# A change to a kernel

A Trainium2 kernel in raw Bass. Each change is traced through the code before it is run; then its result is given, and at the end why.

## The inputs

From the reference program:

~~~python
kernel_name = 'mk_gps_d2_gnn_r16_9a1049'
~~~

The reference program's inputs, by name, type and shape:

~~~text
x: float32 [3125, 256]
src: int32 [100000]
dst: int32 [100000]
edge_attr_128: float32 [100000, 128]
edge_type_8: int32 [100000]
node_type_4: int32 [3125]
L0_gnn_Wn: float32 [256, 256]
L0_gnn_bn: float32 [256]
L0_gnn_We: float32 [256, 128]
L0_gnn_be: float32 [256]
L0_gnn_attn: float32 [1, 1, 256]
L0_mix_w_qkv: float32 [768, 256, 5]
L0_mix_bn_gamma: float32 [768]
L0_mix_bn_beta: float32 [768]
L0_mix_w_dw: float32 [768, 1, 5]
L0_mix_w_pw: float32 [768, 32, 1]
L0_mix_w_res: float32 [256, 512, 1]
L0_mix_b_res: float32 [256]
L0_ffn_gate_w: float32 [256, 16]
L0_ffn_gate_b: float32 [16]
L0_ffn_w1: float32 [16, 256, 512]
L0_ffn_b1: float32 [16, 512]
L0_ffn_w2: float32 [16, 512, 256]
L0_ffn_b2: float32 [16, 256]
L0_ffn_gamma: float32 [256]
L0_ffn_beta: float32 [256]
L1_gnn_k_linears: float32 [4, 256, 256]
L1_gnn_q_linears: float32 [4, 256, 256]
L1_gnn_v_linears: float32 [4, 256, 256]
L1_gnn_a_linears: float32 [4, 256, 256]
L1_gnn_relation_att: float32 [8, 4, 64, 64]
L1_gnn_relation_msg: float32 [8, 4, 64, 64]
L1_gnn_relation_pri: float32 [8, 4]
L1_gnn_skip: float32 [4]
L1_mix_w_norm1: float32 [256]
L1_mix_w_qkv: float32 [256, 768]
L1_mix_w_out: float32 [256, 256]
L1_mix_b_out: float32 [256]
L1_mix_w_norm2: float32 [256]
L1_ffn_Wg: float32 [256, 8]
L1_ffn_bg: float32 [8]
L1_ffn_W1: float32 [8, 256, 512]
L1_ffn_b1: float32 [8, 512]
L1_ffn_W2: float32 [8, 512, 256]
L1_ffn_b2: float32 [8, 256]
~~~

## The kernel

This version passes the check below. Parts that the changes do not touch are left out, as marked.

~~~python
from contextlib import ExitStack
import math
import numpy as np
import concourse.bass as bass
from concourse import mybir
F32 = mybir.dt.float32
I32 = mybir.dt.int32
U32 = mybir.dt.uint32
BF16 = mybir.dt.bfloat16
I16 = mybir.dt.int16
ALU = mybir.AluOpType
ACT = mybir.ActivationFunctionType
X_AX = mybir.AxisListType.X
N = 3125
P = 125
NT = 25
D = 256
# ... lines 18 to 23 left out
BS = 4
# ... lines 25 to 27 left out
CH_DF, CH_DB, CH_CA, CH_CB, CH_OH, CHW = 0, 4 * CB + 4, 8 * CB + 8, 9 * CB + 8, 10 * CB + 8, 10 * CB + 8 + 2 * P
WROW = 2052
MS = (2 * N + 16 * 127) // 128 * 128
NTS = (N + 4 * 127) // 128
# ... lines 32 to 38 stand in the diff
T0 = float(0.5 * math.log((1.0 + MX) / (1.0 - MX)))
BLK = [(500 * b, min(500, N - 500 * b)) for b in range(7)]
HALF = [(250 * b, min(250, N - 250 * b)) for b in range(13)]
GRP = [range(g, g + 5) for g in range(0, NT, 5)]
class Engine:
    def __init__(self, engine, done):
        self.engine, self.done, self.n, self.seen = engine, done, 0, {}
    def wait_ge(self, *marks):
        for m in marks:
            if isinstance(m, list):
                self.wait_ge(*m)
            elif m is not None and self.seen.get(id(m[0]), 0) < m[1]:
                self.seen[id(m[0])] = m[1]
                self.engine.wait_ge(*m)
    def then_inc(self, inst):
        self.n += 1
        inst.then_inc(self.done, 1)
        return (self.done, self.n)
# ... lines 57 to 62 left out
    def then_inc(self, inst):
        self.n += 16
        inst.then_inc(self.landed, 16)
        return (self.landed, self.n)
# ... lines 67 to 69 left out
def build(nc, I, out):
    ctx = ExitStack()
    with ctx:
        def sem(name):
            return ctx.enter_context(nc.semaphore(name))
        vec, act, ten, gps, syn = nc.vector, nc.scalar, nc.tensor, nc.gpsimd, nc.sync
        V, A, T, G, S = (Engine(e, sem(s)) for e, s in ((vec, "vector_done"), (act, "scalar_done"), (ten, "tensor_done"),
                                                        (gps, "gpsimd_done"), (syn, "sync_done")))
# ... lines 78 to 85 left out
        at = {}
# ... lines 87 to 107 left out
        def alternate(first, second, lead):
            live = [first, second]
# ... lines 110 to 123 left out
        bank = [ctx.enter_context(nc.psum_tensor(f"bank{i}", [128, 512], F32)) for i in range(8)]
# ... lines 125 to 127 left out
            def get(self, *dims, parts=128, dt=None):
                n = int(np.prod(dims))
                v = mem[0:parts, self.at:self.at + n]
                self.at += n
                assert self.at <= WIDE, self.at
                if dt is not None:
                    v = v.bitcast(dt)
                if len(dims) == 2:
                    v = v.rearrange("p (a b) -> p a b", b=dims[1])
                if len(dims) == 3:
                    v = v.rearrange("p (a b c) -> p a b c", b=dims[1], c=dims[2])
                return v
# ... lines 140 to 168 left out
        ident = top.get(128)
# ... lines 170 to 185 left out
        X = top.get(NT, D, parts=P)
# ... lines 187 to 193 left out
        def vector_ln_begin(g, src, eps):
            a, b = g[0], g[-1] + 1
            for t in g:
                V.then_inc(vec.bn_stats(st[:, t, :], src[:, t, :]))
# ... lines 198 to 214 left out
        HQ = s2.get(2, N)
        Wc = s2.get(2, 768)
# ... lines 217 to 229 left out
        def tables():
# ... lines 231 to 245 left out
            first = s1.get(1, parts=NT - 1)
# ... lines 247 to 263 left out
            def sync_():
# ... lines 265 to 267 left out
                at["ident", 0] = load_ident.then_inc(syn.dma_start(ident, I["c_ident"]))
# ... lines 269 to 308 left out
            def scalar_():
# ... lines 310 to 314 left out
                load_w.then_inc(act.dma_start(Wc, I["w_qkv"].rearrange("(k p) o -> p k o", p=128)))
# ... lines 316 to 324 left out
            def tensor_():
# ... lines 326 to 330 left out
                for kc in range(2):
                    tm = ten.matmul(bank[6][:, 1:2], attnCB[:, kc, :], WeB[:, kc, 128:129], start=kc == 0, stop=kc == 1)
                at["wB", 0] = T.then_inc(tm)
                T.wait_ge((yield "const", 0))
                def turn(t):
                    T.wait_ge((yield "xn", t), (yield "xT", t - 3))
                    for k in range(2):
                        tp = ten.transpose(bank[t % 3][:, k * P:(k + 1) * P], XNb[t % 3][:, 128 * k:128 * k + 128], ident[0:P, 0:P])
                    at["turned", t] = T.then_inc(tp)
                def turn_steps(i):
# ... lines 341 to 343 left out
                    for w, of in enumerate((etF, dlF, srcF)):
                        tp = ten.transpose(bank[6 + i % 2][:, 128 * w:128 * w + n], of[0:n, k, 128 * c:128 * c + 128], ident[0:n, 0:n])
                    at["step turned", i] = T.then_inc(tp)
                yield from turn(0)
                for t in range(NT):
                    if t + 1 < NT:
                        yield from turn(t + 1)
                    T.wait_ge((yield "xT", t), (yield "added", t - 3))
                    for k in range(2):
                        tm = ten.matmul(bank[3 + t % 3][0:P, 0:D], XTb[t % 3][:, k, :], WnT[:, k, :], start=k == 0, stop=k == 1)
                    at["table", t] = T.then_inc(tm)
                    if 8 <= t < 16:
                        yield from turn_steps(t - 8)
            def vector_():
# ... lines 358 to 364 left out
                V.then_inc(vec.tensor_reduce(first, last, X_AX, ALU.add))
                V.wait_ge(V.now)
                V.then_inc(vec.scalar_tensor_tensor(first, first, 1.0, pid[0:NT - 1, :], ALU.add, ALU.add))
                V.wait_ge(V.now)
                at["reached", 0] = V.then_inc(vec.tensor_scalar(reached, gs[0:NT - 1, :], first[:, 0:1], None, ALU.is_ge))
# ... lines 370 to 375 left out
                V.wait_ge((yield "ident", 0), V.now)
# ... lines 377 to 380 left out
                for k in range(2):
                    n = min(128, NS - 128 * k)
                    for w, of in ((0, TI), (1, JV)):
                        V.then_inc(vec.tensor_tensor_reduce(junk[:, 0:n], of[:, 128 * k:128 * k + n], ident[:, 0:n], 1.0, 0.0,
# ... lines 385 to 410 left out
                def norm(t):
# ... lines 412 to 462 left out
                yield from norm(0)
                yield from norm(1)
                for t in range(NT):
                    if t + 2 < NT:
                        yield from norm(t + 2)
                    hp = HPb[t % 4]
                    V.wait_ge((yield "table", t), (yield "row stored", t - 4))
                    at["added", t] = V.then_inc(vec.tensor_tensor(hp[:, 0:D], bank[3 + t % 3][0:P, 0:D], bnB[0:P, :], ALU.add))
# ... lines 471 to 484 left out
        def tensor_slots(hot, NE):
            ten.matmul(bank[3][0:P, 0:NT * NE], tri[0:P, 0:P], hot, start=True, stop=True)
            return T.then_inc(ten.matmul(bank[4][0:P, 0:NT * NE], ones[0:P, 0:P], hot, start=True, stop=True))
# ... lines 488 to 523 left out
        load_eat = [dma(f"load_eat{i}") for i in range(EAF)]
        load_first_mask, load_first_chain, load_first_hots = (dma(s) for s in ("load_first_mask", "load_first_chain", "load_first_hots"))
        gathered_row = [dma(f"gathered_row{i}") for i in range(KVF)]
        Y = mem[0:P, BASE:BASE + NT * D].rearrange("p (t d) -> p t d", d=D)
        def first_graph():
            LAG = 8
            own = Arena(OWN)
            ring = [own.get(4, HW) for _ in range(KVF)]
            ea = [own.get(4, 128) for _ in range(EAF)]
            Mb = [own.get(4, P) for _ in range(2)]
# ... lines 534 to 543 left out
            zl = own.get(128)
            fw = own.get(128)
            mx = own.get(128)
            eT = own.get(128)
# ... lines 548 to 554 stand in the diff
                def features(g):
                    S.wait_ge((yield "logits", g - EAF))
                    t = syn.value_load(REG[0:1, 1, g:g + 1], min_val=0, max_val=NTI - 1)
                    at["ea", g] = load_eat[g % EAF].then_inc(
                        syn.dma_start(ea[g % EAF].rearrange("p i e -> p (i e)"), I["eat"][bass.ds(t, 1), :, :].rearrange("a p e -> (a p) e")))
# ... lines 560 to 582 left out
            def gpsimd_graph():
                for g in range(NS):
                    G.wait_ge((yield "weighted sums", g - KVF))
                    for c in range(4):
                        token = gathered_row[g % KVF].then_inc(indirect(ring[g % KVF][:, c, :], None, hp_d, SI[:, g, c:c + 1]))
                    at["gathered", g] = token
                    yield
            def tensor_graph():
                def logits(g):
# ... lines 592 to 598 left out
                    for i in range(4):
                        for k in range(2):
                            ten.matmul(links[32 * (s + k):32 * (s + k) + 32, 0:128], Wpad[:, 31 - i:63 - i], ea[(g + k) % EAF][:, i, :],
                                       start=i == 0, stop=False)
                    for k in range(2):
                        at["logits", g + k] = T.then_inc(
                            ten.matmul(links[32 * (s + k):32 * (s + k) + 4, 0:128], ring[(g + k) % KVF][:, :, D + 1], ident,
                                       start=False, stop=True))
                def turn_ends(n):
                    T.wait_ge((yield "scanned", n), (yield "ratio out", n - 1))
                    ten.transpose(links[0:1, 128:256], mx[:, 0:1], ident)
                    at["ends", n] = T.then_inc(ten.transpose(links[0:1, 256:384], mx[:, 127:128], ident))
                def columns(n):
                    T.wait_ge((yield "carries", n))
                    at["columns", n] = T.then_inc(ten.matmul(links[:, 384:386], carried, ident[0:33, 0:33:32], start=True, stop=True))
                def turn_back(n):
                    T.wait_ge((yield "exp", n))
                    ten.transpose(links[:, 128:256], eT, ident)
# ... lines 617 to 625 stand in the diff
                    chained = 0 <= n < NB
                    if 2 <= g <= NS and g % 2 == 0:
                        yield from logits(g - 2)
                    if chained and s == 1:
# ... lines 630 to 638 left out
            def scalar_graph():
                for g in range(NS + LAG):
# ... lines 641 to 645 left out
                    if s == 0 and 0 <= n - 1 < NB:
                        A.wait_ge((yield "weights", n - 1), (yield "weighted", BS * (n - 3) + BS - 1), (yield "added", BS * (n - 3)))
                        act.activation(ex[(n - 1) % 2], used(links[:, 128:256]), ACT.Copy)
                        at["ex", n - 1] = at["ratio out", n - 1] = A.then_inc(act.activation(Rv[(n - 1) % 2], links[0:P, 386:387], ACT.Copy))
                    k = g - LAG
                    if 0 <= k < NS:
                        A.wait_ge((yield "ex", k // BS), (yield "logits", k))
                        for i in range(4):
                            w = act.activation(ring[k % KVF][:, i, 0:D + 1], ring[k % KVF][:, i, 0:D + 1], ACT.Identity,
                                               scale=ex[k // BS % 2][:, k % BS, i:i + 1])
                        at["weighted", k] = A.then_inc(w)
                    yield
                    if s == 0 and 0 <= n < NB:
                        A.wait_ge((yield "logits", BS * n + BS - 1), (yield "shifted", n - 1))
                        at["logit rows", n] = A.then_inc(act.activation(zl, links[:, 0:128], ACT.Identity, bias=beC))
                    yield
            def vector_graph():
# ... lines 663 to 669 left out
                def carry(n):
                    V.then_inc(vec.tensor_copy(lf[:, 0:1], sf[:, CB:CB + 1]))
                    V.wait_ge((yield "ends", n), (yield "chain", n))
                    vec.tensor_copy(steps(lf[:, 1:CB + 1]), used(links[0:1, 256:384]))
                    V.then_inc(vec.tensor_copy(steps(lb[:, 0:CB]), used(links[0:1, 128:256])))
# ... lines 675 to 683 left out
                def shift(n):
                    V.wait_ge((yield "columns", n))
                    V.then_inc(vec.tensor_copy(cols, links[:, 384:386]))
# ... lines 687 to 692 left out
                def one_hot(g):
                    V.wait_ge((yield "summed", g - 2))
                    at["one-hot", g] = V.then_inc(vec.tensor_tensor(Mb[g % 2], bc(iota[:, 0:P], 1, 4), bc(DL0[:, g, :], 2, P), ALU.is_equal))
                def add(g):
                    V.wait_ge((yield "summed", g), (yield "added", g - 1), (yield "ex", g // BS))
# ... lines 698 to 706 stand in the diff
                    V.then_inc(vec.memset(v, 0.0))
                V.wait_ge(V.now)
                at["chain ones", 0] = V.then_inc(vec.memset(ratio[32:33, :], 1.0))
                for g in range(NS + LAG + 2):
# ... lines 711 to 717 left out
                    if s < 3 and 0 <= n < NB:
                        yield from (scan, carry, shift)[s](n)
                    yield
            TB = [own.get(6, 250) for _ in range(2)]
# ... lines 722 to 728 stand in the diff
            bsc = own.get(6)
            bbi = own.get(6)
            wres = own.get(4, D)
            brB = own.get(D)
            wdwC = own.get(6)
            ss3, ss4, f3, f4, n4 = sm
            FX = X
# ... lines 736 to 742 left out
            def vector_prepare():
# ... lines 744 to 753 left out
                vector_slots(b, 4, NTS, tauI, (yield "typed sums", 0))
# ... lines 755 to 775 left out
            def scalar_mixer():
# ... lines 777 to 788 left out
                at["row norm", 0] = A.then_inc(act.activation(ss, ss, ACT.Sqrt))
# ... lines 790 to 810 left out
                at["final norm", 0] = A.then_inc(act.activation(ss3, ss3, ACT.Sqrt))
                for m in range(NT):
                    A.wait_ge((yield "res", m), A.now)
                    A.then_inc(act.activation(junk, FX[:, m, :], ACT.Square, accum_out=ss4[:, m:m + 1]))
                yield
                A.wait_ge(A.now)
                at["out norm", 0] = A.then_inc(act.activation(ss4, ss4, ACT.Sqrt))
                A.wait_ge((yield "out norm floor", 0))
                at["tanh", 0] = A.then_inc(act.activation(f4, n4, ACT.Tanh))
                yield
            def tensor_mixer():
                yield
                for t in range(NT):
                    T.wait_ge((yield "h0", t), (yield "h0 out", t - 3))
                    for k in range(2):
                        tp = ten.transpose(bank[2 + t % 3][:, k * P:(k + 1) * P], H0b[t % 3][:, 128 * k:128 * k + 128], ident[0:P, 0:P])
                    at["h0 turned", t] = T.then_inc(tp)
                    yield
                T.wait_ge((yield "types", 0))
                at["typed sums", 0] = tensor_slots(mk, 4)
                T.wait_ge((yield "h0 out", NT - 1), (yield "prepared", 0))
                k = 0
                for oc in range(6):
                    for b, (l0, n) in enumerate(BLK):
                        T.wait_ge((yield "conv out", k - 6))
                        for q in range(2):
                            tm = ten.matmul(bank[2 + k % 6][:, 0:n], Wc[:, q, 128 * oc:128 * oc + 128], HQ[:, q, l0:l0 + n],
                                            start=q == 0, stop=q == 1)
                        at["conv", k] = T.then_inc(tm)
                        k += 1
                        yield
                T.wait_ge((yield "conv out", 41))
                yield
                yield from alternate(tensor_blocks(0), tensor_blocks(1), 13)
                yield
                yield
            def vector_mixer():
# ... lines 848 to 850 left out
                V.wait_ge((yield "row norm", 0))
# ... lines 852 to 887 left out
                for t in range(NT):
                    V.wait_ge((yield "h0 turned", t))
                    at["h0 out", t] = V.then_inc(vec.tensor_copy(HQ[:, :, P * t:P * t + P],
                                                                 bank[2 + t % 3][:, 0:2 * P].rearrange("p (k n) -> p k n", k=2)))
                    yield
                yield from vector_prepare()
                k = 0
                for oc in range(6):
                    V.wait_ge(V.now)
                    for b, (l0, n) in enumerate(BLK):
                        V.wait_ge((yield "conv", k))
                        at["conv out", k] = V.then_inc(vec.bn_stats(bst[:, b, :], bank[2 + k % 6][:, 0:n]))
                        k += 1
                        yield
                    c1, c2 = bsc[:, oc:oc + 1], bbi[:, oc:oc + 1]
                    V.wait_ge(V.now)
                    V.then_inc(vec.bn_aggr(bmv[:, oc, :], bst))
                    V.wait_ge(V.now)
                    at["variance", oc] = V.then_inc(vec.tensor_scalar(c1, bmv[:, oc, 1:2], 1e-5, None, ALU.add))
# ... lines 907 to 913 left out
                    at["batch norm", oc] = V.then_inc(vec.tensor_tensor(c2, bnb[:, oc:oc + 1], c2, ALU.subtract))
# ... lines 915 to 919 left out
                V.wait_ge((yield "final norm", 0))
                V.then_inc(vec.tensor_scalar(ss3, ss3, 1e-15, None, ALU.max))
                V.wait_ge(V.now)
                V.then_inc(vec.reciprocal(f3, ss3))
                V.wait_ge(V.now)
                V.then_inc(vec.scalar_tensor_tensor(f3, ss3, T0, f3, ALU.min, ALU.mult))
                V.wait_ge(V.now)
                for m in range(NT):
                    at["res", m] = V.then_inc(vec.scalar_tensor_tensor(FX[:, m, :], FX[:, m, :], f3[:, m:m + 1], brB[0:P, :],
                                                                       ALU.mult, ALU.add))
                yield
                V.wait_ge((yield "out norm", 0))
                at["out norm floor", 0] = V.then_inc(vec.tensor_scalar(n4, ss4, 1e-15, None, ALU.max))
# ... lines 933 to 936 left out
                V.wait_ge(V.now, *late)
                for m in range(NT):
                    V.then_inc(vec.scalar_tensor_tensor(X[:, m, :], FX[:, m, :], f4[:, m:m + 1], XL[:, m, :], ALU.mult, ALU.add))
# ... lines 940 to 948 stand in the diff
                    l0, n = HALF[b]
                    tb = TB[z][:, :, 0:n]
                    A.wait_ge((yield "final", z, f - 1))
                    f += n // P
                    for oc in range(7):
                        if oc < 6:
                            A.wait_ge((yield "block conv", z, 6 * m + oc))
                            at["block relu", z, 6 * m + oc] = A.then_inc(act.activation(
                                tb[:, oc, :], bank[PAIR[z][oc % 2]][:, 0:n], ACT.Relu, bias=bbi[:, oc:oc + 1], scale=bsc[:, oc:oc + 1]))
                        if oc:
                            A.wait_ge(at["block relu", z, 6 * m + oc - 1])
                            at["square", z, 12 * m + oc - 1] = A.then_inc(act.activation(SB[:, oc - 1, 0:n], tb[:, oc - 1, :], ACT.Square))
# ... lines 961 to 963 left out
                    A.wait_ge((yield "norm sum", z, 2 * m), (yield "block out", z, m - 1))
                    at["block norm", z, 2 * m] = A.then_inc(act.activation(nb[0][:, 0:n], psn[:, 0:n], ACT.Sqrt))
                    for _ in range(3):
                        yield
                    for oc in range(6):
                        A.wait_ge((yield "pointwise out", z, 6 * m + oc))
                        at["square", z, 12 * m + 6 + oc] = A.then_inc(
                            act.activation(RD[:, oc, 0:n], bank[PAIR[z][oc % 2]][:, 0:n], ACT.Square))
# ... lines 972 to 974 left out
                    A.wait_ge((yield "norm sum", z, 2 * m + 1))
                    at["block norm", z, 2 * m + 1] = A.then_inc(act.activation(nb[0][:, 0:n], psn[:, 0:n], ACT.Sqrt))
                    for _ in range(16):
                        yield
                    for q in range(4):
                        A.wait_ge((yield "attended", z, 4 * m + q))
                        at["attended square", z, 4 * m + q] = A.then_inc(
                            act.activation(RD[:, q, 0:n], attended(tb, SB, n)[q], ACT.Square))
# ... lines 983 to 985 left out
                        yield
                    m += 1
                    yield
# ... lines 989 to 995 stand in the diff
                    l0, n = HALF[b]
                    tb = TB[z][:, :, 0:n]
                    T.wait_ge((yield "attended", z, 4 * m - 1), (yield "final out", z, f - 1))
                    for oc in range(6):
                        T.wait_ge((yield "block relu", z, 6 * m + oc - 2 if oc >= 2 else -1))
                        for q in range(2):
                            tm = ten.matmul(bank[PAIR[z][oc % 2]][:, 0:n], Wc[:, q, 128 * oc:128 * oc + 128], HQ[:, q, l0:l0 + n],
                                            start=q == 0, stop=q == 1)
                        at["block conv", z, 6 * m + oc] = T.then_inc(tm)
                        yield
                    for _ in range(2):
                        yield
                    T.wait_ge((yield "squares", z, 2 * m))
# ... lines 1009 to 1016 stand in the diff
                                  (yield "pointwise out", z, 6 * m + oc - 2 if oc >= 2 else -1))
                        at["pointwise sum", z, 6 * m + oc] = T.then_inc(
                            ten.matmul(ps[:, 0:n], Wd[:, oc, :], tb[:, oc, :], start=True, stop=True))
                        yield
# ... lines 1021 to 1042 stand in the diff
                        f += 1
                        yield
# ... lines 1045 to 1051 stand in the diff
                    V.wait_ge(norm)
                    V.then_inc(vec.tensor_scalar(nb[0][:, 0:n], nb[0][:, 0:n], 1e-15, None, ALU.max))
                    V.wait_ge(V.now)
                    V.then_inc(vec.reciprocal(nb[1][:, 0:n], nb[0][:, 0:n]))
                    V.wait_ge(V.now)
                    V.then_inc(vec.scalar_tensor_tensor(nb[1][:, 0:n], nb[0][:, 0:n], T0, nb[1][:, 0:n], ALU.min, ALU.mult))
# ... lines 1058 to 1060 left out
                for b in WHICH[z]:
                    l0, n = HALF[b]
# ... lines 1063 to 1065 left out
                    V.wait_ge((yield "square", z, 12 * m + 5), (yield "final", z, f - 1))
                    at["squares", z, 2 * m] = over_channels(nb[1], SB[:, :, 0:n], n)
                    for _ in range(3):
                        yield
# ... lines 1070 to 1078 stand in the diff
                        V.wait_ge((yield "pointwise sum", z, 6 * m + oc))
                        at["pointwise out", z, 6 * m + oc] = V.then_inc(
                            vec.tensor_scalar(SB[:, oc, 0:n], ps[:, 0:n], 0.0, None, ALU.max) if oc < 4 else
# ... lines 1082 to 1088 stand in the diff
                    V.wait_ge((yield "norm sum", z, 2 * m + 1))
                    factor(n, (yield "block norm", z, 2 * m + 1))
                    f2, g2 = nb[1][:, 0:n], nb[0][:, 0:n]
                    V.then_inc(vec.tensor_tensor(g2, f2, f2, ALU.mult))
                    V.wait_ge(V.now)
                    for v, r_, q in ((tb[:, 4:6, :], RD[:, 0:2, 0:n], tb[:, 0:2, :]), (SB[:, 4:6, 0:n], RD[:, 2:4, 0:n], SB[:, 0:2, 0:n])):
# ... lines 1095 to 1111 left out
                        at["block out", z, m] = V.then_inc(vec.tensor_tensor(v, v, q, ALU.mult))
                        yield
                    V.wait_ge(V.now)
                    vs = attended(tb, SB, n)
                    for q in range(4):
                        V.wait_ge((yield "heads", z, 4 * m + q))
                        at["attended", z, 4 * m + q] = V.then_inc(
                            vec.tensor_tensor(vs[q], vs[q], bank[PAIR[z][q % 2]][:, 0:n], ALU.mult))
                        yield
                    yield
                    V.wait_ge((yield "attended square", z, 4 * m + 3))
                    at["attended squares", z, m] = over_channels(nb[1], RD[:, 0:4, 0:n], n)
                    yield
# ... lines 1125 to 1133 stand in the diff
                    if m == len(WHICH[z]):
                        at["blocks done", z] = V.now
                    yield
            turns = 645
# ... lines 1138 to 1147 left out
        def experts(low, mid, high, NE, y, base, wall, b2, gw, gb, func, weighted, before, finish):
# ... lines 1149 to 1184 left out
            def scalar_():
# ... lines 1186 to 1188 left out
                A.wait_ge((yield "sums read", 0 if before is not no_sums else -1))
# ... lines 1190 to 1194 left out
                if weighted:
                    A.wait_ge((yield "gap", 0))
                    at["gap exp", 0] = A.then_inc(act.activation(wb, wb, ACT.Exp))
                for s in range(nsl):
                    A.wait_ge((yield "first", s), (yield "second", s - 2))
# ... lines 1200 to 1205 left out
            def tensor_():
                def turn_y(t):
                    T.wait_ge((yield "y", t if before is not no_sums else -1), (yield "yT", t - 2))
                    for k in range(2):
                        tp = ten.transpose(bank[t % 2][:, k * P:(k + 1) * P], y[:, t, 128 * k:128 * k + 128], ident[0:P, 0:P])
                    at["y turned", t] = T.then_inc(tp)
                yield from turn_y(0)
                for t in range(NT):
# ... lines 1214 to 1216 left out
                    for k in range(2):
                        tm = ten.matmul(bank[2 + t // 5][0:P, NE * (t % 5):NE * (t % 5) + NE], yTb[t % 3][:, k, :], gwc[:, k, :],
                                        start=k == 0, stop=k == 1)
                    at["logits", t] = T.then_inc(tm)
                T.wait_ge((yield "chosen", 4))
                at["group sums", 0] = tensor_slots(cm.rearrange("p t e -> p e t"), NE)
                for c in range(10):
                    T.wait_ge((yield "row places", c), (yield "tile places", c))
                    for i in range(5):
                        tm = ten.matmul(bank[5][:, 0:nsl], row[c % 2][:, i, :], tile[c % 2][:, i, :], start=c + i == 0, stop=c == 9 and i == 4)
                    at["numbers", c] = T.then_inc(tm)
                def turn(s):
                    T.wait_ge((yield "slot rows", s), (yield "xT", s - 2))
                    for k in range(2):
                        tp = ten.transpose(bank[s % 2][:, 128 * k:128 * k + 128], xb[s % 4][:, 128 * k:128 * k + 128], ident)
                    at["turned", s] = T.then_inc(tp)
                def second(s):
                    T.wait_ge((yield "hidden", s), (yield "slot out", s - 3), (yield "number out", 0))
                    for c in range(4):
                        tm = ten.matmul(bank[5 + s % 3][:, 0:D], hTb[s % 2][:, c, :], wbuf[s % 4][:, 1024 + D * c:1024 + D * c + D],
                                        start=c == 0, stop=c == 3)
                    at["second", s] = T.then_inc(tm)
                yield from turn(0)
                for s in range(nsl):
# ... lines 1241 to 1244 left out
                    for c in range(4):
                        for q in range(2):
                            tm = ten.matmul(b[:, 128 * c:128 * c + 128], w[:, 512 * q + 128 * c:512 * q + 128 * c + 128],
                                            xTb[s % 2][:, q, :], start=q == 0, stop=q == 1)
                    at["first", s] = T.then_inc(tm)
# ... lines 1250 to 1253 left out
            def vector_():
# ... lines 1255 to 1259 left out
                at["numbers one", 0] = V.then_inc(vec.tensor_scalar(nidF, nidF, 1.0, None, ALU.add))
# ... lines 1261 to 1278 left out
                vector_slots(sb, NE, nsl, esI[0:P, :], (yield "group sums", 0))
# ... lines 1280 to 1303 left out
                if weighted:
# ... lines 1305 to 1315 left out
                if weighted:
# ... lines 1317 to 1322 left out
                def copy_x(s):
                    V.wait_ge((yield "turned", s), (yield "first", s - 2))
# ... lines 1325 to 1340 left out
                for t in range(NT):
                    pair = gb_[t % 4]
                    V.wait_ge((yield "pair", t))
                    for k, wk in ((0, wa), (1, wb)):
                        if weighted:
# ... lines 1346 to 1431 left out
        def first_sums(who):
# ... lines 1433 to 1437 left out
            if who == "scalar":
                for k, g in enumerate(GRP):
                    A.wait_ge((yield "sums variance", k))
                    at["sums deviation", k] = scalar_ln_root(g)
                    if k:
                        A.wait_ge((yield "sums normal", k - 1))
                        for t in GRP[k - 1]:
                            at["y", t] = scalar_ln_end(t, Y, X)
                A.wait_ge((yield "sums normal", 4))
                for t in GRP[4]:
                    at["y", t] = scalar_ln_end(t, Y, X)
            if who == "vector":
# ... lines 1450 to 1453 left out
                for k, g in enumerate(GRP):
# ... lines 1455 to 1457 left out
                    for m in g:
                        at["sums read", 0] = V.then_inc(vec.tensor_tensor(X[:, m, :], X[:, m, :], acc0[0:P, m, 0:D], ALU.add))
                    V.wait_ge(V.now)
                    at["sums variance", k] = vector_ln_begin(g, X, 1e-5)
                    if k:
                        V.wait_ge((yield "sums deviation", k - 1))
                        at["sums normal", k - 1] = vector_ln_end(GRP[k - 1])
                V.wait_ge((yield "sums deviation", 4))
                at["sums normal", 4] = vector_ln_end(GRP[4])
        def first_finish(who, k=None):
# ... lines 1468 to 1483 left out
            if who == "scalar":
                for k, g in enumerate(GRP):
                    A.wait_ge((yield "first variance", k))
# ... lines 1487 to 1496 left out
            def second_norm(k):
                a, b = GRP[k][0], GRP[k][-1] + 1
                V.wait_ge((yield "first deviation", k))
# ... lines 1500 to 1537 left out
        def relations():
# ... lines 1539 to 1554 left out
            def tensor_():
# ... lines 1556 to 1560 left out
                def typed(s):
                    T.wait_ge((yield "xT", s), (yield "kv", s - 1), (yield "q rest", s - 1))
                    tau = ten.value_load(tauI[0:1, s:s + 1], min_val=0, max_val=3)
                    for m, ps, done in ((0, bank[1][:, 0:D], None), (2, bank[1][:, D:2 * D], "kv raw"), (1, bank[2][:, 0:D], "q raw")):
                        for k in range(2):
                            tm = ten.matmul(ps, XTb[s % 2][:, k, :], LWv[m][:, k, bass.ds(tau, 1), :].rearrange("p a n -> p (a n)"),
                                            start=k == 0, stop=k == 1)
                        if done:
                            at[done, s] = T.then_inc(tm)
# ... lines 1570 to 1574 left out
                def relate(s):
                    T.wait_ge((yield "kvT", s), (yield "scaled relations", 0))
# ... lines 1577 to 1630 left out
            def vector_():
# ... lines 1632 to 1635 left out
                for hc in range(2):
                    v = RA[0][:, hc, :].rearrange("p (r i d) -> p r i d", r=8, i=2)
                    at["scaled relations", 0] = V.then_inc(vec.tensor_tensor(
# ... lines 1639 to 1699 left out
            def scalar_mixer():
# ... lines 1701 to 1711 left out
                A.wait_ge((yield "mean square", 0))
# ... lines 1713 to 1730 left out
                for i in range(NT + 1):
# ... lines 1732 to 1738 left out
                    if i:
                        A.wait_ge((yield "h", i - 1), (A.done, A.n - 1))
                        at["h square", i - 1] = A.then_inc(act.activation(jk[i % 2], HM[:, i - 1, :], ACT.Square, accum_out=sso[:, i - 1:i]))
# ... lines 1742 to 1748 left out
                A.wait_ge((yield "h mean square", 0))
                at["h root", 0] = A.then_inc(act.activation(r1, r1, ACT.Sqrt))
                yield
            def tensor_mixer():
# ... lines 1753 to 1759 left out
                def keys(t):
                    T.wait_ge((yield "x1T", t), (yield "k", t - 1), (yield "v", t - 1))
                    for k in range(2):
                        tm = ten.matmul(bank[6][0:P, :], x1T[t % 2][:, k, :], wq[:, k, 256:768], start=k == 0, stop=k == 1)
                    at["mixer kv raw", t] = at["x1T free", t] = T.then_inc(tm)
                def kv_sum(t):
                    T.wait_ge((yield "k", t), (yield "v", t))
                    for c in range(2):
                        tm = ten.matmul(bank[7][:, 129 * c:129 * c + 129], kph[t % 2][:, 128 * c:128 * c + 128], vv[t % 2][:, c, :],
                                        start=t == 0 and c == 0, stop=t == NT - 1 and c == 1)
                    at["kv sum", t] = T.then_inc(tm)
                def queries(t):
                    T.wait_ge((yield "x1T", NT + t), (yield "out added", t - 2), (yield "q", t - 1))
                    for c in range(2):
                        for k in range(2):
                            tm = ten.matmul(bank[6][:, c * P:(c + 1) * P], wq[:, k, 128 * c:128 * c + 128], x1T[(NT + t) % 2][:, k, :],
                                            start=k == 0, stop=k == 1)
                    at["mixer q raw", t] = at["x1T free", NT + t] = T.then_inc(tm)
# ... lines 1778 to 1782 left out
                T.wait_ge((yield "wq scaled", 0))
# ... lines 1784 to 1796 left out
                for i in range(NT + 1):
# ... lines 1798 to 1803 left out
                    if i < NT:
                        T.wait_ge((yield "q", i), (yield "kv matrix", 0), (yield "o", i - 1))
                        for c in range(2):
                            tm = ten.matmul(bank[7][0:P, 132 * c:132 * c + 132], qph[i % 2][:, c, :], KVm[:, c, :], start=True, stop=True)
                        at["attended", i] = T.then_inc(tm)
# ... lines 1809 to 1820 left out
            def vector_mixer():
                V.wait_ge((yield "mixer weights", 0))
                for k in range(2):
                    at["wq scaled", 0] = V.then_inc(vec.tensor_scalar(wq[:, k, :], wq[:, k, :], wn1[:, k:k + 1], None, ALU.mult))
# ... lines 1825 to 1828 left out
                V.wait_ge((yield "square sums", 4))
                at["mean square", 0] = V.then_inc(vec.tensor_scalar(r1, sso, 1.0 / D, 1e-6, ALU.mult, ALU.add))
# ... lines 1831 to 1833 left out
                def norm(u):
# ... lines 1835 to 1862 left out
                for i in range(NT + 1):
# ... lines 1864 to 1866 left out
                    if i < NT:
                        V.wait_ge((yield "q exp", i), (yield "attended", i - 2), (yield "out row", i - 1))
                        at["q", i] = V.then_inc(vec.scalar_tensor_tensor(
                            qph[i % 2], bank[6][:, 0:2 * P].rearrange("p (c n) -> p c n", c=2), 0.0, em2[i % 2], ALU.max, ALU.add))
                    if i:
                        V.wait_ge((yield "out row", i - 1))
                        at["out added", i - 1] = at["h", i - 1] = V.then_inc(
# ... lines 1874 to 1876 left out
                    if i < NT:
                        pv = bank[7][0:P, 0:264].rearrange("p (c w) -> p c w", c=2)
                        z, o = zt[i % 2], oo[i % 2]
                        V.wait_ge((yield "attended", i))
# ... lines 1881 to 1892 left out
                V.wait_ge((yield "h square", NT - 1))
                at["h mean square", 0] = V.then_inc(vec.tensor_scalar(r1, sso, 1.0 / D, 1e-6, ALU.mult, ALU.add))
# ... lines 1895 to 1897 left out
                for t in range(NT):
                    V.wait_ge((yield "first sum", t))
                    at["h norm", t] = V.then_inc(vec.scalar_tensor_tensor(HM[:, t, :], HM[:, t, :], r1[:, t:t + 1], wn2[0:P, :], ALU.mult, ALU.mult))
# ... lines 1901 to 1926 left out
        def second_graph():
# ... lines 1928 to 1933 left out
            Mb = [own.get(4, P) for _ in range(3)]
# ... lines 1935 to 1948 left out
            Rv = [own.get(4, parts=P) for _ in range(2)]
# ... lines 1950 to 1984 left out
            def tensor_():
                def expand(g):
# ... lines 1987 to 1989 left out
                    for k in range(4):
                        b = bank[(2 * g + k // 2) % 4]
                        for x_ in range(3):
                            tm = ten.matmul(b[:, D * (k % 2):D * (k % 2) + D], MTb[g % 3][:, 128 * k:128 * k + 128], q[x_],
                                            start=x_ == 0, stop=x_ == 2)
                    at["expanded", g] = T.then_inc(tm)
                def add(g):
                    w = vw[g % 3].rearrange("p i h d -> p i (h d)")
                    T.wait_ge((yield "weighted", g), (yield "one-hot", g), (yield "added", g - 2))
                    for k in range(4):
                        tm = ten.matmul(bank[4 + g % 2][0:P, 0:RW], Mb[g % 3][:, k, :], w[:, k, :], start=k == 0, stop=k == 3)
# ... lines 2001 to 2051 left out
            def vector_():
# ... lines 2053 to 2107 left out
                def add(g):
                    V.wait_ge((yield "summed", g), (yield "added", g - 1), (yield "ratio out", g // BS))
                    ps = bank[4 + g % 2][0:P, 0:RW].rearrange("p (h d) -> p h d", h=4)
# ... lines 2111 to 2117 left out
                        at["added", g] = V.then_inc(vec.tensor_tensor(a, a, ps, ALU.add))
# ... lines 2119 to 2147 left out
        def typed_sums():
            ar = Arena(after_acc)
            den = ar.get(NT, 4, parts=P)
            AL = ar.get(2, 1024)
# ... lines 2152 to 2185 left out
            def tensor_():
# ... lines 2187 to 2194 left out
                for m in range(NT):
                    T.wait_ge((yield "aggT", m))
                    for half in range(2):
                        ps = bank[(2 * m + half) % 4]
                        T.wait_ge((yield "masked", 2 * m + half - 4))
                        for k in range(2):
                            tm = ten.matmul(ps[0:P, :], agT[m % 3][:, k, :], AL[:, k, 512 * half:512 * half + 512], start=k == 0, stop=k == 1)
# ... lines 2202 to 2204 left out
            def vector_():
# ... lines 2206 to 2219 left out
                for k, g in enumerate(GRP):
                    V.wait_ge((yield "x", k))
                    for m in g:
                        if m + 2 < NT:
                            yield from aggregate(m + 2)
                        for half in range(2):
                            ps = bank[(2 * m + half) % 4]
# ... lines 2227 to 2314 left out
~~~

## The check

Each version is built for the chip and then run in the instruction-level simulator with its race detector on. The run must end, and the outputs must be finite and agree with the reference within bounds. A version can fail by a data race, a semaphore race, a deadlock, NaN or inf, wrong values, a read of memory that it has not written, or a refusal by the build. The simulator fills memory that was never written with NaN and refuses most reads of bytes that still belong to an earlier tile.

## Change 1, to the kernel above

~~~diff
--- before.py
+++ after.py
@@ -32,7 +32,7 @@
 RW = 260
 HW = 258
 KVF = 11
-EAF = 5
+EAF = 4
 BIG = 1.0e30
 PADN = 4000
 MX = float(np.float32(0.99999))
@@ -548,7 +548,7 @@
             ex = [own.get(BS, 4) for _ in range(2)]
             cols = own.get(2)
             Rv = [own.get(1, parts=P) for _ in range(2)]
-            sums, links = bank[0], bank[1]
+            sums, links = (bank[0], bank[4], bank[7]), bank[1]
             used = lambda v: v.rearrange("p (s x) -> p s x", s=BS)[:, :, 0:4]
             steps = lambda v: v.rearrange("p (s i) -> p s i", s=BS)
             def sync_graph():
@@ -617,9 +617,9 @@
                     T.wait_ge((yield "hots", n))
                     at["ratio row", n] = at["weights", n] = T.then_inc(ten.matmul(links[0:P, 386:387], hots, ratio, start=True, stop=True))
                 def add(g):
-                    T.wait_ge((yield "weighted", g), (yield "one-hot", g), (yield "added", g - 1))
+                    T.wait_ge((yield "weighted", g), (yield "one-hot", g), (yield "added", g - 3))
                     for k in range(4):
-                        tm = ten.matmul(sums[0:P, 0:D + 1], Mb[g % 2][:, k, :], ring[g % KVF][:, k, 0:D + 1], start=k == 0, stop=k == 3)
+                        tm = ten.matmul(sums[g % 3][0:P, 0:D + 1], Mb[g % 2][:, k, :], ring[g % KVF][:, k, 0:D + 1], start=k == 0, stop=k == 3)
                     at["summed", g] = at["weighted sums", g] = T.then_inc(tm)
                 for g in range(NS + LAG + 1):
                     n, s = g // BS - 1, g % BS
@@ -698,9 +698,9 @@
                     j = vec.value_load(REG[0:1, 0, g:g + 1], min_val=0, max_val=NT - 1)
                     a = acc[0:P, bass.ds(j, 1), 0:D + 1].rearrange("p a d -> p (a d)")
                     if g % BS == 0:
-                        at["added", g] = V.then_inc(vec.scalar_tensor_tensor(a, a, Rv[g // BS % 2], sums[0:P, 0:D + 1], ALU.mult, ALU.add))
+                        at["added", g] = V.then_inc(vec.scalar_tensor_tensor(a, a, Rv[g // BS % 2], sums[g % 3][0:P, 0:D + 1], ALU.mult, ALU.add))
                     else:
-                        at["added", g] = V.then_inc(vec.tensor_tensor(a, a, sums[0:P, 0:D + 1], ALU.add))
+                        at["added", g] = V.then_inc(vec.tensor_tensor(a, a, sums[g % 3][0:P, 0:D + 1], ALU.add))
                 V.then_inc(vec.memset(acc, 0.0))
                 at["masks zero", 0] = V.then_inc(vec.memset(mask, 0.0))
                 for v in (sf, lb, carried, hots, ratio):
@@ -722,7 +722,7 @@
             SLOTS = own.at
             SBs = [own.get(6, 250) for _ in range(2)]
             RDs = [own.get(7, 250) for _ in range(2)]
-            nbs = [[v[:, k, :] for k in (4, 5, 6)] for v in RDs]
+            nbs = [[v[:, 4, :], v[:, 5, :], v[:, 6, :], own.get(250)] for v in RDs]
             Wd = own.get(6, 128)
             bst = own.get(7, 6)
             bmv = own.get(6, 2)
@@ -940,9 +940,8 @@
                 yield
             WHICH = ((0, 2, 4, 6, 8, 10, 12), (1, 3, 5, 7, 9, 11))
             PAIR = ((2, 3), (5, 6))
-            NORM = FINAL = (4, 7)
             def scalar_blocks(z):
-                SB, RD, nb, psn = SBs[z], RDs[z], nbs[z], bank[NORM[z]]
+                SB, RD, nb, psn = SBs[z], RDs[z], nbs[z], bank[PAIR[z][0]]
                 A.wait_ge((yield "batch norm", 5))
                 m = f = 0
                 for b in WHICH[z]:
@@ -989,7 +988,7 @@
             def attended(tb, SB, n):
                 return [tb[:, 4, :], tb[:, 5, :], SB[:, 4, 0:n], SB[:, 5, 0:n]]
             def tensor_blocks(z):
-                SB, RD, nb, psn = SBs[z], RDs[z], nbs[z], bank[NORM[z]]
+                SB, RD, nb, psn = SBs[z], RDs[z], nbs[z], bank[PAIR[z][0]]
                 T.wait_ge((yield "pointwise", 0))
                 m = f = 0
                 for b in WHICH[z]:
@@ -1009,8 +1008,7 @@
                     at["norm sum", z, 2 * m] = T.then_inc(ten.matmul(psn[:, 0:n], ones, nb[1][:, 0:n], start=True, stop=True))
                     for _ in range(3):
                         yield
-                    T.wait_ge((yield "first squares", z, m), (yield "block norm", z, 2 * m))
-                    at["first squares in", z, m] = T.then_inc(ten.matmul(psn[:, 0:n], ident, nb[2][:, 0:n], start=True, stop=False))
+                    T.wait_ge((yield "scaled", z, m), (yield "block norm", z, 2 * m))
                     for oc in range(6):
                         ps = bank[PAIR[z][oc % 2]]
                         T.wait_ge((yield "square", z, 12 * m + 6 + oc - 2 if oc >= 2 else -1),
@@ -1021,22 +1019,23 @@
                     for _ in range(2):
                         yield
                     T.wait_ge((yield "squares", z, 2 * m + 1))
+                    ten.matmul(psn[:, 0:n], ident, nb[3][:, 0:n], start=True, stop=False)
                     at["norm sum", z, 2 * m + 1] = T.then_inc(ten.matmul(psn[:, 0:n], ones, nb[2][:, 0:n], start=False, stop=True))
                     for _ in range(16):
                         yield
                     for q in range(4):
                         kk = tb[:, 2 + q, :] if q < 2 else SB[:, q, 0:n]
-                        T.wait_ge((yield "block out", z, m), (yield "attended", z, 4 * m + q - 2 if q >= 2 else -1))
+                        T.wait_ge((yield "block out", z, m), (yield "block norm", z, 2 * m + 1), (yield "attended", z, 4 * m + q - 2 if q >= 2 else -1))
                         at["heads", z, 4 * m + q] = T.then_inc(
                             ten.matmul(bank[PAIR[z][q % 2]][:, 0:n], blk, kk, start=True, stop=True))
                         yield
                     vs = attended(tb, SB, n)
-                    ps = bank[FINAL[z]]
                     for _ in range(2):
                         yield
                     T.wait_ge((yield "attended squares", z, m), (yield "attended", z, 4 * m + 3), (yield "block norm", z, 2 * m + 1))
                     for m0 in range(0, n, P):
-                        T.wait_ge((yield "final out", z, f - 1))
+                        ps = bank[PAIR[z][f % 2]]
+                        T.wait_ge((yield "final out", z, f - 2))
                         for q in range(4):
                             ten.matmul(ps[0:P, 0:D], vs[q][:, m0:m0 + P], wres[:, q, :], start=q == 0, stop=q == 3)
                         at["final", z, f] = T.then_inc(ten.matmul(ps[0:P, D:D + 1], nb[1][:, m0:m0 + P], ones[:, 0:1], start=True, stop=True))
@@ -1045,7 +1044,7 @@
                     m += 1
                     yield
             def vector_blocks(z):
-                SB, RD, nb, psn = SBs[z], RDs[z], nbs[z], bank[NORM[z]]
+                SB, RD, nb, psn = SBs[z], RDs[z], nbs[z], bank[PAIR[z][0]]
                 V.wait_ge((yield "conv", 41))
                 m = f = 0
                 def factor(n, norm):
@@ -1070,9 +1069,9 @@
                     V.wait_ge((yield "norm sum", z, 2 * m))
                     factor(n, (yield "block norm", z, 2 * m))
                     at["scaled", z, m] = V.then_inc(vec.tensor_tensor(tb, tb, bc(nb[1][:, 0:n], 1, 6), ALU.mult))
-                    V.then_inc(vec.tensor_scalar(nb[2][:, 0:n], nb[0][:, 0:n], T0, None, ALU.min))
-                    V.wait_ge(V.now)
-                    at["first squares", z, m] = V.then_inc(vec.tensor_tensor(nb[2][:, 0:n], nb[2][:, 0:n], nb[2][:, 0:n], ALU.mult))
+                    V.then_inc(vec.tensor_scalar(nb[3][:, 0:n], nb[0][:, 0:n], T0, None, ALU.min))
+                    V.wait_ge(V.now)
+                    V.then_inc(vec.tensor_tensor(nb[3][:, 0:n], nb[3][:, 0:n], nb[3][:, 0:n], ALU.mult))
                     yield
                     for oc in range(6):
                         ps = bank[PAIR[z][oc % 2]]
@@ -1082,7 +1081,7 @@
                             vec.tensor_copy(SB[:, oc, 0:n], ps[:, 0:n]))
                         yield
                     yield
-                    V.wait_ge((yield "square", z, 12 * m + 11), (yield "first squares in", z, m), V.now)
+                    V.wait_ge((yield "square", z, 12 * m + 11), V.now)
                     at["squares", z, 2 * m + 1] = over_channels(nb[2], RD[:, 0:6, 0:n], n)
                     for _ in range(3):
                         yield
@@ -1125,9 +1124,9 @@
                     for m0 in range(0, n, P):
                         tile = (l0 + m0) // P
                         V.wait_ge((yield "final", z, f))
-                        V.then_inc(vec.tensor_copy(FX[:, tile, :], bank[FINAL[z]][0:P, 0:D]))
+                        V.then_inc(vec.tensor_copy(FX[:, tile, :], bank[PAIR[z][f % 2]][0:P, 0:D]))
                         at["final out", z, f] = V.then_inc(
-                            vec.tensor_copy(ss3[:, tile:tile + 1], bank[FINAL[z]][0:P, D:D + 1]))
+                            vec.tensor_copy(ss3[:, tile:tile + 1], bank[PAIR[z][f % 2]][0:P, D:D + 1]))
                         f += 1
                         yield
                     m += 1
~~~

### Trace

1. The hunks in order.
 - `EAF` goes 5 to 4: one `ea` buffer and one `load_eat` semaphore fewer.
 - `sums` goes from bank 0 to banks 0, 4, 7.
 - Tensor `add` waits `added` g-3 and writes `sums[g % 3]`.
 - Vector `add` reads `sums[g % 3]`.
 - `nbs` gains a fourth buffer of 250 words per z.
 - `NORM`/`FINAL` go; `psn` becomes bank 2 (z=0) or 5 (z=1).
 - The ident matmul moves beside the ones matmul and reads `nb[3]`. The waits become `scaled` and `block norm`.
 - `heads` also waits `block norm` 2m+1; `final` alternates over `PAIR` with `final out` f-2.
 - Vector puts the min and square in `nb[3]`, drops the `first squares in` wait, and reads `final` from `PAIR[z][f % 2]`.

2. Does `EAF = 4` reuse an `ea` buffer too early? `features(g)` waits `logits` g-4. g=0..3 fill slots 0..3; g=4 waits `logits` 0 and refills slot 0. The `logits` mark of g is on a matmul issued after every ea matmul of the pair, and the Trainium skill's tensor engine page says matmuls complete in program order. Slot 0 is therefore free. Each slot has its own semaphore, so no two loads in flight share one.

3. Can this stall? The tensor pair (4,5) needs ea 4 and 5. These wait for logits 0 and 1, both from the pair (0,1). In the middle, pair (40,41) needs features 41, which waits logits 37 from pair (36,37). No cycle arises in the printed lines. The placing of chain and mask loads between features lies in lines 560 to 582, left out. For even g the wait moves from pair (g-6,g-5) to (g-4,g-3), issued at tensor iteration g-2. A cycle would need sync to hold a block's chain load back behind features several steps ahead; nothing printed shows that.

4. Triple `sums`. g=0 writes bank 0, g=1 bank 4, g=2 bank 7, g=3 bank 0 after `added` 0. At g=50, bank 7 waits `added` 47, the last reader of bank 7. Vector `add(50)` reads `sums[2]` after `summed` 50: the same index on both sides. Columns 0:257 are 1028 bytes, inside a bank, and `start=k == 0` begins each group afresh.

5. Who last used banks 4 and 7? In `tables`, vector reads `bank[3 + t % 3]`, so bank 4 at t=22. `turn_steps` writes `bank[6 + i % 2]`, whose readers are left out but can only be vector or scalar. `add(g)` waits `one-hot` g and `weighted` g, marks of vector and scalar counters. These come later in queues that the Trainium skill's PSUM page calls strict FIFO, so both sets of earlier reads precede. Within the graph, printed PSUM work uses only `links`, bank 1. After it, `h0 turned` 2 takes bank 4 and conv k=5 takes bank 7, following `h0` and `h0 out` marks that come after the accumulations. This closes.

6. Did the old `added` g-1 wait protect something else? `Mb[g % 2]` is guarded by `summed` g-2 on vector, the ring by `weighted sums` g-KVF, and `Rv` and `ex` by scalar waits of their own. `links` writes wait `scanned`, `carries`, `exp` and `hots`. None leaned on it.

7. Space. `own` continues from graph to mixer: one `ea` less is 4*128 = 512 words, and two new buffers are 500. The end moves down 12 words, 48 bytes. `SLOTS` moves down 512 words, with 500 more words behind it before `Wd`. The assertion on `WIDE` sees no growth.

8. `psn` as bank 2, m=0. Convs oc=0,2,4 use bank 2 and oc=1,3,5 bank 3. `norm sum` 0 waits `squares` 0, which waits `square` 5. Scalar issues that after relu 5, hence after relu 4's read of bank 2. Pointwise oc=0 then writes bank 2; it follows the wait on `block norm` 0, the read of psn. It reads `tb`, covered by `scaled`. The `block norm` wait is kept, and `scaled` takes the place of `first squares`.

9. Second sum. `squares` 1 waits `square` 11, after the scalar reads of oc=4 and 5. Each of those waited `pointwise out`, the vector read. So bank 2 is idle. The ident matmul has `start=True, stop=False` and the ones matmul directly follows with `start=False`; nothing clears the bits between. The sum has the same two terms as before.

10. `nb[3]`. It reads `nb[0]` after the max, which `factor` waited for; `V.wait_ge(V.now)` separates min from square. The tensor reads it after `squares` 1, a later vector mark. The next rewrite, m=1, follows vector's wait on `norm sum` 2, issued after the m=0 ident matmul. Scalar squares go to RD rows 0..5, while `nb[3]` is outside RD.

11. Does losing `first squares in` expose `nb[2]`? Its remaining reader is the ones matmul of block m-1. Before `over_channels(nb[2])` of block m, vector has waited `norm sum` 2m, a later matmul. It is protected.

12. `heads` q=0 writes bank 2 after `block norm` 2m+1 and q=1 writes bank 3, whose last readers preceded `squares` 2m+1. q=2,3 wait `attended` q-2. The added wait cannot stall, because `block out` already needs that norm through `factor`.

13. `final`. n=250, P=125, so two finals per block. f=0 uses bank 2, f=1 bank 3, after `attended` 4m+3. Block 1: f=2 waits `final out` 0. The next convs wait `final out` f-1, the newer of the two reads, which covers both. Last block z=0 is b=12, n=125: f=12, bank 2, waits f=10. The index -2 is a negative key like `added`, t-3; the resolver is left out. `FX` and `ss3` read the same `f % 2` on vector. The two matmuls into one bank use different columns, the first group being finished. z=0 holds banks 2,3 and z=1 5,6, so the chains never meet.

14. The yield counts of all generators are unchanged, so `alternate` interleaves as before. The earlier `scaled` mark asks less of tensor than `first squares` did.

15. The riskiest new access is `psn` in a bank shared with pointwise and heads outputs. The line `T.wait_ge((yield "scaled", z, m), (yield "block norm", z, 2 * m))` and the `block norm` term before `heads` close it. What remains is sync's unseen ordering with four `ea` slots. The forecast is that the version passes.

Verdict before the run: it passes the check (chance of passing: 90 in 100).

### Result

The version failed with a data race.

~~~text
PsumBankConflict: PSUM bank conflict (core 0): PE WRITE(bank4) and the earlier DVE READ(bank4) both use PSUM bank 4, partitions 0-31, and nothing orders them: the earlier instruction is DVE instruction #383 and engine PE is only synchronized with DVE instructions through #380.
Prior Instruction I-1708 : DVE BNStats wait:S[tensor_done]>=102 out=[dt.float32@mem_set+51410:[[52800, 128], [1, 6]]] in=[dt.float32@bank4_set:[[512, 128], [1, 500]]]  update:S[vector_done]++1
Current Instruction I-1796 :  PE Matmult wait:S[scalar_done]>=88 out=[dt.float32@bank4_set:[[512, 125], [1, 257]]] in=[dt.float32@mem_set+19261:[[52800, 128], [1, 257]], dt.float32@mem_set+32129:[[52800, 128], [1, 125]]] start_tensor_calc=True stop_tensor_calc=False tile_size=(128, 128) tile_position=(0, 0) 
~~~

## Trying a fix

Matmult I-1796 is the graph's `add`, 257 columns into `sums[1]`, bank 4. BNStats I-1708, vector instruction #383, is the mixer's `conv out` reading 500 columns of bank 4 through `bank[2 + k % 6]`; tensor has followed vector only through #380. Step 5 wrongly puts the mixer after the accumulations: the two are interleaved. `add` waits `added` g-3, the graph's own reader, never `conv out`. The new `sums` tuple set this off; the change emptied banks 4 and 7 only in the blocks. A repair must take convolutions off both banks: 2, 3, 5, 6 remain, so reuse needs `conv out` k-4. Bank 7 (k=5) has the same slip. `h0 turned` and `typed sums` also use bank 4, but tensor waits `h0 out` 24 and `prepared` before any convolution, and this `add` comes later.

~~~diff
--- before.py
+++ after.py
@@ -833,7 +833,7 @@
                 for oc in range(6):
                     for b, (l0, n) in enumerate(BLK):
-                        T.wait_ge((yield "conv out", k - 6))
+                        T.wait_ge((yield "conv out", k - 4))
                         for q in range(2):
-                            tm = ten.matmul(bank[2 + k % 6][:, 0:n], Wc[:, q, 128 * oc:128 * oc + 128], HQ[:, q, l0:l0 + n],
+                            tm = ten.matmul(bank[(2, 3, 5, 6)[k % 4]][:, 0:n], Wc[:, q, 128 * oc:128 * oc + 128], HQ[:, q, l0:l0 + n],
                                             start=q == 0, stop=q == 1)
                         at["conv", k] = T.then_inc(tm)
@@ -897,5 +897,5 @@
                     for b, (l0, n) in enumerate(BLK):
                         V.wait_ge((yield "conv", k))
-                        at["conv out", k] = V.then_inc(vec.bn_stats(bst[:, b, :], bank[2 + k % 6][:, 0:n]))
+                        at["conv out", k] = V.then_inc(vec.bn_stats(bst[:, b, :], bank[(2, 3, 5, 6)[k % 4]][:, 0:n]))
                         k += 1
                         yield
~~~

Convolutions now leave banks 4 and 7 to the graph, and writer and reader use the same index. `conv out` k-4 is the last reader of the reused bank. The plain yields stay, so the interleaving should too. The closer wait could stall tensor if vector trails by more than four turns, but the wait on `prepared` before k=0 is at least as close. The early bank 4 use by `typed sums` likely precedes the first `add` there. Later block races may still have been hidden. Chance of passing: 82 in 100.

The patched version passed the check.

The pass confirms that freeing banks 4 and 7 of convolutions cures the race, not run on a chip. It gives up two convolution banks. "A repair must take convolutions off both banks" is too strong: a `sums` of banks 0 and 4 would need them off bank 4 alone, and explicit cross-waits could serve instead. The message bears out "this `add` comes later": the BNStats reads a convolution's result, so that convolution, and the waits before it, stand ahead of the `add` in tensor's queue.

## Why change 1 failed

By the Trainium skill's PSUM page, two engines on one bank and quadrant must be ordered, whatever the columns. Before the change the split itself protected these lines: the graph held banks 0 and 1, the mixer banks 2 to 7. By the same page a real overlap raises `PSUM_COLLISION` with corrupted reads. The add could also overwrite conv results before they are read (harm on a chip, not run).

The trace in hindsight. Step 5 assumed that the mixer starts after the graph and quoted no line for it. For bank 4 it listed only `h0 turned` 2 and missed `typed sums` and the convs with k % 6 == 2. The `h0` marks order turns inside the mixer, not against `added` or `summed`.

The printed code pointed to overlap. `tensor_mixer` and `tensor_graph` are generators of the same `first_graph`, with yields spread through both. Their buffers come from one `own` with no reset printed between them, which step 7 added up without drawing the consequence.

Step 4 checked `sums` only against its own readers, and step 6 looked only inside the graph. Step 15 then named the wrong access as riskiest.

In the patched version `h0 turned` and `tensor_slots` for `typed sums` still share bank 4 with the graph. Tensor's waits on `h0 out` and `prepared` before the convolutions protect an `add` that comes after them in its queue. The message puts the reported `add` there in the failed build. In the patched version that place, and the order of `prepared` after the last read of `typed sums`, rest on lines that are left out; `add(g)` names none of those marks.

Step 14 is too broad as well: the bare yields are unchanged, but `heads` gains a keyed yield and the vector side loses one, and `alternate` is not printed in full.

To carry over. When a change gives a PSUM bank to one generator, list every use of that bank in the code that may run beside it, interleaved generators and computed indices such as `2 + k % 6` included, and find the wait that orders each pair across engines that shares a 32-partition quadrant.
